# A change to a kernel

A Trainium2 kernel in raw Bass. Each change is traced through the code before it is run; then its result is given, and at the end why.

## The inputs

From the reference program:

~~~python
kernel_name = 'mk_prb_d1_jaxref_r8_9ae71d'
_drawn_inputs = setup_inputs
def setup_inputs(seed: int=0):
    np.random.seed(seed)
    _w = jnp.asarray
    def _L0_attn_setup():
        import jax, jax.numpy as jnp
        import numpy as np
        IN_DIM = 128
        OUT_DIM = 128
        key = jax.random.key(seed)
        ks = jax.random.split(key, 7)
        B, S = (4, 256)
        x = jax.random.normal(ks[0], (B, S, IN_DIM), dtype=jnp.float32)
        s = 1.0 / np.sqrt(IN_DIM)
        Wk = jax.random.uniform(ks[1], (OUT_DIM, IN_DIM), minval=-s, maxval=s, dtype=jnp.float32)
        Wq = jax.random.uniform(ks[2], (OUT_DIM, IN_DIM), minval=-s, maxval=s, dtype=jnp.float32)
        Wv = jax.random.uniform(ks[3], (OUT_DIM, IN_DIM), minval=-s, maxval=s, dtype=jnp.float32)
        bk = jax.random.uniform(ks[4], (OUT_DIM,), minval=-s, maxval=s, dtype=jnp.float32)
        bq = jax.random.uniform(ks[5], (OUT_DIM,), minval=-s, maxval=s, dtype=jnp.float32)
        bv = jax.random.uniform(ks[6], (OUT_DIM,), minval=-s, maxval=s, dtype=jnp.float32)
        return {'x': x, 'Wk': Wk, 'bk': bk, 'Wq': Wq, 'bq': bq, 'Wv': Wv, 'bv': bv}
    _L0_attn_in = _L0_attn_setup()
    def _L0_ffn_setup():
        import jax, jax.numpy as jnp
        import numpy as np
        D_MODEL = 128
        D_HIDDEN = 512
        NUM_BANKS = 16
        NUM_SELECTED = 2
        key = jax.random.key(seed)
        ks = jax.random.split(key, 7)
        s = 0.02
        return {'tensor': jax.random.normal(ks[0], (4, 128, D_MODEL), dtype=jnp.float32), 'Wr': jax.random.normal(ks[1], (D_MODEL, NUM_BANKS), dtype=jnp.float32) * s, 'br': jnp.zeros((NUM_BANKS,), dtype=jnp.float32), 'W1': jax.random.normal(ks[2], (NUM_BANKS, D_MODEL, D_HIDDEN), dtype=jnp.float32) * s, 'b1': jnp.zeros((NUM_BANKS, D_HIDDEN), dtype=jnp.float32), 'W2': jax.random.normal(ks[3], (NUM_BANKS, D_HIDDEN, D_MODEL), dtype=jnp.float32) * s, 'b2': jnp.zeros((NUM_BANKS, D_MODEL), dtype=jnp.float32)}
    _L0_ffn_in = _L0_ffn_setup()
    _d = {'L0_attn_x': _L0_attn_in['x'], 'L0_attn_Wk': _L0_attn_in['Wk'], 'L0_attn_bk': _L0_attn_in['bk'], 'L0_attn_Wq': _L0_attn_in['Wq'], 'L0_attn_bq': _L0_attn_in['bq'], 'L0_attn_Wv': _L0_attn_in['Wv'], 'L0_attn_bv': _L0_attn_in['bv'], 'L0_ffn_Wr': _L0_ffn_in['Wr'], 'L0_ffn_br': _L0_ffn_in['br'], 'L0_ffn_W1': _L0_ffn_in['W1'], 'L0_ffn_b1': _L0_ffn_in['b1'], 'L0_ffn_W2': _L0_ffn_in['W2'], 'L0_ffn_b2': _L0_ffn_in['b2']}
    _x0 = _d['L0_attn_x']
    _d['L0_attn_x'] = jax.random.normal(jax.random.fold_in(jax.random.key(seed), 1), (2, 1024, 128), dtype=_x0.dtype)
    del _x0
    return _d
def setup_inputs(seed=0):
    import zlib
    import numpy as np
    out = dict(_drawn_inputs(seed))
    spreads = {'L0_ffn_br': (0.0, 0.617), 'L0_ffn_b1': (0.0, 0.8), 'L0_ffn_b2': (0.0, 0.621)}
    factors = {'L0_attn_bk': 64.0,
     'L0_attn_bq': 30.672,
     'L0_ffn_Wr': 3.811,
     'L0_ffn_W1': 7.095,
     'L0_ffn_W2': 5.466,
     'L0_attn_Wq': 3.09}
    for name, (base, spread) in spreads.items():
        noise = np.random.default_rng([zlib.crc32(name.encode()), seed]).standard_normal(out[name].shape)
        drawn = base * np.exp(spread * noise) if base else spread * noise
        out[name] = jnp.asarray(drawn.astype(out[name].dtype))
    for name, factor in factors.items():
        out[name] = (out[name] * factor).astype(out[name].dtype)
    return out
~~~

## The kernel

This version passes the check below. Parts that the changes do not touch are left out, as marked.

~~~python
from contextlib import ExitStack
import concourse.bass as bass
from concourse import mybir
ALU = mybir.AluOpType
ACT = mybir.ActivationFunctionType
AX = mybir.AxisListType
F32 = mybir.dt.float32
F16 = mybir.dt.float16
I32 = mybir.dt.int32
P = 128
HUGE = 3.0e38
def attention_and_top2_experts(nc, x, Wk, bk, Wq, bq, Wv, bv, Wr, br, W1, b1, W2, b2, out):
    B, S, D = x.shape
    E = Wr.shape[1]
    HID = W1.shape[2]
    K = 2
    NT = B * S // P
    TB = S // P
    NCH = HID // P
    TILES = K * NT + E - 1
    EPS = 1e-5
    SCALE = float(D) ** -0.5
    G = 4
    NG = NT // G
    assert D == P and HID == NCH * P
    ROW = 2 * D + 4
    W1_HI, W1_LO, KIT_AT = 0, HID, 2 * HID
    W2_HI, W2_LO, SEL, B2F = 0, HID, 2 * HID, (2 * HID + P) // 2
    CF = B2F + D
    KIT = 2 * (CF + 1)
    EW = KIT_AT + KIT
    RAW = 6
    WG = 2
    NST, NHB, NYB = 6, 3, 4
# ... lines 35 to 41 stand in the diff
    with ExitStack() as ctx:
        def sb(name, shape, dt):
            return ctx.enter_context(nc.sbuf_tensor(name, shape, dt))
        def sem(name):
            return ctx.enter_context(nc.semaphore(name))
        xin = sb("xin", [P, NT, D], F32)
        xn = sb("xn", [P, NT, D], F32)
# ... lines 49 to 51 left out
        v = sb("v", [P, NT, D], F32)
        wts = sb("wts", [P, E, EW], F16)
        raw = sb("raw", [P, RAW, 2, HID], F32)
        probsT = sb("probsT", [P, 2, G * P], F32)
        wr = sb("wr", [P, E], F32)
        brb = sb("brb", [P, E], F32)
        bqk = sb("bqk", [P, 2], F32)
        bvb = sb("bvb", [P, D], F32)
        b1rows = sb("b1rows", [P, HID], F32)
        b1parts = sb("b1parts", [P, HID], F16)
# ... lines 62 to 66 left out
        ident = sb("ident", [P, P], F32)
        ident16 = sb("ident16", [P, P], F16)
        causal = sb("causal", [P, P], F32)
        before = sb("before", [P, P], F16)
        ones16 = sb("ones16", [P, P], F16)
        ones = sb("ones", [P, P], F32)
        tileno = sb("tileno", [P, TILES + 1], F32)
        scratch_i = sb("scratch_i", [P, TILES + 1], I32)
# ... lines 75 to 82 left out
        posi = sb("posi", [P, K, NT], I32)
        posr = sb("posr", [P, K, NT], I32)
        slotrow = sb("slotrow", [P, K, NT], I32)
        cnt = sb("cnt", [P, E], I32)
        ntile = sb("ntile", [P, E], I32)
        ntilef = sb("ntilef", [P, E], F32)
        cum = sb("cum", [P, E], F32)
        start = sb("start", [P, E], F32)
        expertf = sb("expertf", [1, TILES + 1], F32)
# ... lines 92 to 105 stand in the diff
        rsum = sb("rsum", [P, NT], F32)
        rinv = sb("rinv", [P, NT], F32)
# ... lines 108 to 110 left out
        stage_w, hid_w, xslot_w, ybuf_w = NST * KIT, NHB * 2 * HID, 3 * 2 * D, NYB * 2 * D
# ... lines 112 to 122 left out
        wqkv = early(3 * D).rearrange("p (n d) -> p n d", n=3)
        wqkvT = early(3 * D).rearrange("p (n d) -> p n d", n=3)
        b1cols = early(E * NCH).rearrange("p (e c) -> p e c", e=E)
        b1sq = early(E * NCH).rearrange("p (e c) -> p e c", e=E)
# ... lines 127 to 133 left out
        pairs = raw[:, 0:4, :, :].rearrange("p r w h -> p (r w h)").rearrange(
            "p (t k d) -> p t k d", k=K, d=D)
        slots_i = slot_space[:, :].bitcast(I32).rearrange(
            "p (t c) -> p t c", t=TILES)
        rows_i = slot_space[:, 0:K * NT * ROW].bitcast(I32).rearrange(
            "p (k t c) -> p k t c", k=K, t=NT)
        wts_f = wts[:, :, :].rearrange("p e c -> p (e c)").bitcast(F32).rearrange("p (e c) -> p e c", e=E)
        stage_f = space[:, 0:stage_w].bitcast(F32).rearrange(
            "p (s c) -> p s c", s=NST)
        wts_i = wts[:, :, :].rearrange("p e c -> p (e c)").bitcast(I32).rearrange("p (e c) -> p e c", e=E)
        stage_i = space[:, 0:stage_w].bitcast(I32).rearrange("p (s c) -> p s c", s=NST)
        pS = [ctx.enter_context(nc.psum_tensor(f"pS{n}", [P, 1024], F32)) for n in range(2)]
        pT = [ctx.enter_context(nc.psum_tensor(f"pT{n}", [P, 512], F32)) for n in range(2)]
        pO = [ctx.enter_context(nc.psum_tensor(f"pO{n}", [P, 512], F32)) for n in range(2)]
# ... lines 148 to 153 stand in the diff
        blank_sent = sem("blank_sent")
        rows_sent = sem("rows_sent")
        slots_in = [sem(f"slots_in{n}") for n in range(NXG)]
# ... lines 157 to 162 left out
        consts = sem("consts")
        pool_step = sem("pool_step")
        dve_step = sem("dve_step")
        wT_done = sem("wT_done")
        wT_copied = sem("wT_copied")
# ... lines 168 to 183 left out
        xbv_done = sem("xbv_done")
        sq_done = sem("sq_done")
# ... lines 186 to 193 stand in the diff
        exp_done = sem("exp_done")
        pt_done = sem("pt_done")
# ... lines 196 to 198 left out
        o_read = sem("o_read")
        xs_done = sem("xs_done")
        xs_copied = sem("xs_copied")
        l1_done = sem("l1_done")
        hi_done = sem("hi_done")
        lo_done = sem("lo_done")
# ... lines 205 to 213 left out
        def high_part(e):
            return wts[:, e, 0:4 * HID].rearrange("p (w a h) -> p w a h", w=2, a=2)[:, :, 0, :]
        def low_part(e):
            return wts[:, e, 0:4 * HID].rearrange("p (w a h) -> p w a h", w=2, a=2)[:, :, 1, :]
# ... lines 218 to 233 stand in the diff
                r = 2 * n % RAW
# ... lines 235 to 247 stand in the diff
                sp.dma_start(slots[:, a:z, :], slots_v[:, a:z, :]).then_inc(slots_in[n], 16)
            sp.wait_ge(expert_done, 1)
            sp.wait_ge(wlo_done, E)
            sp.wait_ge(b2_in, 16)
            for j in range(TILES):
                e = nc.s_assert_within(
                    sp.value_load(expert[0:1, j:j + 1]), 0, E - 1,
                    skip_runtime_bounds_check_because="a count of experts, held to E - 1 by a min")
                if j >= NST:
                    sp.wait_ge(y_done, j - NST + 1)
                sp.dma_start(stage_i[:, j % NST, :],
                             wts_i[:, bass.ds(e, 1), KIT_AT // 2:EW // 2].rearrange("p a c -> p (a c)")).then_inc(staged[j % NST], 16)
            for n in range(NYB):
                sp.wait_ge(y_sent[n], 16 * len(range(n, TILES, NYB)))
            for n in range(NYL):
                sp.dma_start(pairs[:, TYL * n:TYL * n + TYL, :, :],
                             pairs_v[:, TYL * n:TYL * n + TYL, :, :]).then_inc(pairs_in[n], 16)
            for n in range(NYL):
                sp.wait_ge(res_done, n + 1)
                sp.dma_start(out_v[:, TYL * n:TYL * n + TYL, :], xin[:, TYL * n:TYL * n + TYL, :]).then_inc(out_sent, 16)
            sp.wait_ge(out_sent, 16 * NYL)
        @block.gpsimd
        def _(pool):
            made = [0]
            def step(ins):
                made[0] += 1
                ins.then_inc(pool_step, 1)
                pool.wait_ge(pool_step, made[0])
            pool.memset(epsc[:, :], EPS)
# ... lines 277 to 282 stand in the diff
            pool.memset(before[:, :], 1.0)
            for e in range(E):
                pool.memset(rev[:, e, :], float(E - e))
# ... lines 286 to 288 left out
            step(pool.memset(ones[:, :], 1.0))
            pool.affine_select(out=before[:, :], in_=before[:, :], compare_op=ALU.is_gt, fill=0.0,
                               base=0, pattern=[[1, P]], channel_multiplier=-1)
            for k in range(K):
                pool.iota(rows_i[:, k, :, D:D + 2], pattern=[[K * P, NT], [0, 2]], base=k, channel_multiplier=K)
            pool.memset(causal[:, :], 0.0)
            step(pool.iota(scratch_i[:, :], pattern=[[1, TILES + 1]], base=0, channel_multiplier=0))
            pool.tensor_copy(tileno[:, :], scratch_i[:, :])
            pool.affine_select(out=causal[:, :], in_=causal[:, :], compare_op=ALU.is_ge, fill=-HUGE,
# ... lines 298 to 313 stand in the diff
            for t in range(NT):
# ... lines 315 to 320 stand in the diff
                pool.wait_ge(y_done, j + 1)
                pool.indirect_dma_start(pairs_dram, bass.IndirectOffsetOnAxis(ap=slots_i[:, j, D:D + 1], axis=0),
                                        ybuf[:, j % NYB, :], None, bounds_check=NT * P * K - 1,
# ... lines 324 to 339 stand in the diff
                nc.scalar.activation(std[:, G * g:G * g + G], mv[:, G * g:G * g + G, 1], ACT.Sqrt,
                                     bias=epsc[:, :]).then_inc(std_done, 1)
            def xT_copy(g):
                act.wait_ge(xT_done, g + 1)
                nc.scalar.copy(xT[:, G * P * g:G * P * (g + 1)], pT[g % 2][:, :]).then_inc(xT_copied, 1)
            def rows_hi(g):
                act.wait_ge(xn_done, g + 1)
                nc.scalar.copy(rows[:, 0, G * g:G * g + G, 0:D], xn[:, G * g:G * g + G, :]).then_inc(hi_rows, 1)
            for g in range(NG):
# ... lines 349 to 352 left out
            xT_copy(NG - 1)
            rows_hi(NG - 1)
            def squares(e):
# ... lines 356 to 364 stand in the diff
                    nc.scalar.activation(to[:, G * P * g:G * P * (g + 1)], pA(3 * g + n), ACT.Identity,
                                         bias=bqk[:, n:n + 1]).then_inc(proj_copied, 1)
# ... lines 367 to 382 stand in the diff
                if t >= 2:
                    act.wait_ge(pt_done, groups_until(t - 1))
                nc.scalar.activation(probs[:, t % 2, 0:n], pS[t % 2][:, 0:n], ACT.Exp, bias=negm[:, t:t + 1],
                                     scale=SCALE, accum_out=rsum[:, t:t + 1]).then_inc(exp_done, 1)
            def probsT_copy(t):
                u = groups_until(t)
                n = min(t % TB + 1, G) * P
                act.wait_ge(pt_done, u + 1)
# ... lines 391 to 403 stand in the diff
                    act.wait_ge(l1_done, j - 2)
                nc.scalar.copy(xslot[:, j % 3, :], pT[j % 2][:, :].bitcast(F16)[:, 0:2 * D]).then_inc(xs_copied, 1)
# ... lines 406 to 415 left out
        def _(dve):
            made = [0]
            def step(ins):
                made[0] += 1
                ins.then_inc(dve_step, 1)
                dve.wait_ge(dve_step, made[0])
            def moments(g):
                dve.wait_ge(x_in[g], 16)
                for t in range(G * g, G * g + G):
                    ins = dve.bn_stats(stats[:, t, :], xin[:, t, :])
                step(ins)
                for t in range(G * g, G * g + G):
                    ins = dve.bn_aggr(mv[:, t, :], stats[:, t, :])
                ins.then_inc(var_done, 1)
            def normalise(g):
                dve.wait_ge(std_done, g + 1)
                step(dve.reciprocal(rstd[:, G * g:G * g + G], std[:, G * g:G * g + G]))
                for t in range(G * g, G * g + G):
                    ins = dve.tensor_scalar(xn[:, t, :], xin[:, t, :], mv[:, t, 0:1], rstd[:, t:t + 1],
                                            ALU.subtract, ALU.mult)
                ins.then_inc(xn_done, 1)
            def rows_lo(g):
                dve.wait_ge(hi_rows, g + 1)
                step(dve.tensor_tensor(rows[:, 0, G * g:G * g + G, D:2 * D], xn[:, G * g:G * g + G, :],
# ... lines 440 to 445 stand in the diff
                    moments(g + 1)
                normalise(g)
# ... lines 448 to 454 stand in the diff
                return a[:, :, None].broadcast_to([P, E, NT])
            def over_experts(a):
                return a[:, None, :].broadcast_to([P, E, NT])
            def by_token(a):
                return a.rearrange("p e t -> p t e")
            step(dve.tensor_tensor(lg[:, :, :], pO[0][:, 0:NT * E].rearrange("p (t e) -> p e t", e=E),
                                   over_tiles(brb[:, :]), ALU.add))
            step(dve.tensor_reduce(best[:, 0, :], by_token(lg[:, :, :]), AX.X, ALU.max))
            for k, logits in enumerate((lg, lg2)):
                step(dve.tensor_tensor(hit[:, :, :], logits[:, :, :], over_experts(best[:, k, :]), ALU.is_equal))
                step(dve.tensor_tensor(hit[:, :, :], hit[:, :, :], rev[:, :, :], ALU.mult))
                step(dve.tensor_reduce(pick[:, :], by_token(hit[:, :, :]), AX.X, ALU.max))
                step(dve.tensor_tensor(oh[:, k, :, :], rev[:, :, :], over_experts(pick[:, :]), ALU.is_equal))
                if k == 0:
                    step(dve.scalar_tensor_tensor(out=lg2[:, :, :], in0=oh[:, 0, :, :], scalar=-HUGE,
                                                  in1=lg[:, :, :], op0=ALU.mult, op1=ALU.add))
                    step(dve.tensor_reduce(best[:, 1, :], by_token(lg2[:, :, :]), AX.X, ALU.max))
# ... lines 472 to 477 stand in the diff
            def flat(a):
                return a.rearrange("p e t -> p (e t)")
            step(dve.tensor_tensor_scan(flat(incl[:, :, :]), flat(keep[:, :, :]), total, 0.0, ALU.mult, ALU.add))
            step(dve.tensor_tensor(flat(pos[:, :, :]), flat(incl[:, :, :]), total, ALU.subtract))
            step(dve.tensor_tensor(flat(pos[:, :, :]), flat(pos[:, :, :]), rank, ALU.add))
            step(dve.tensor_scalar(cnt[:, :], incl[:, :, NT - 1], float(P - 1), None, ALU.add))
            step(dve.tensor_scalar(ntile[:, :], cnt[:, :], P.bit_length() - 1, None, ALU.logical_shift_right))
            step(dve.tensor_copy(ntilef[:, :], ntile[:, :]))
            step(dve.tensor_tensor_scan(cum[:, :], ones[:, 0:E], ntilef[:, :], 0.0, ALU.mult, ALU.add))
            step(dve.tensor_tensor(start[:, :], cum[:, :], ntilef[:, :], ALU.subtract))
            step(dve.scalar_tensor_tensor(out=pos[:, :, :], in0=over_tiles(start[:, :]), scalar=float(P),
                                          in1=pos[:, :, :], op0=ALU.mult, op1=ALU.add))
            for k in range(K):
                step(dve.tensor_tensor(hit[:, :, :], oh[:, k, :, :], pos[:, :, :], ALU.mult))
                step(dve.tensor_reduce(posk[:, k, :], by_token(hit[:, :, :]), AX.X, ALU.add))
            step(dve.tensor_copy(posi[:, :, :], posk[:, :, :]))
            dve.tensor_scalar(posr[:, :, :], posi[:, :, :], P.bit_length() - 1, None, ALU.logical_shift_right)
            step(dve.tensor_scalar(posi[:, :, :], posi[:, :, :], P - 1, None, ALU.bitwise_and))
            dve.scalar_tensor_tensor(out=slotrow[:, :, :], in0=posi[:, :, :], scalar=float(TILES),
                                     in1=posr[:, :, :], op0=ALU.mult, op1=ALU.add).then_inc(slotrow_done, 1)
            step(dve.tensor_tensor(past[:, :, :], cum[0:1, None, :].broadcast_to([1, TILES + 1, E]),
                                   tileno[0:1, :, None].broadcast_to([1, TILES + 1, E]), ALU.is_le))
            step(dve.tensor_reduce(expertf[:, :], past[:, :, :], AX.X, ALU.add))
            dve.tensor_scalar(expert[:, :], expertf[:, :], float(E - 1), None, ALU.min).then_inc(expert_done, 1)
            dve.wait_ge(ex_done, 1)
# ... lines 503 to 526 stand in the diff
            def row_max(t):
                i = t % TB
                sc = pS[t % 2]
                dve.wait_ge(s_done, t + 1)
                if i:
                    step(dve.tensor_reduce(m0[:, t:t + 1], sc[:, 0:i * P], AX.X, ALU.max))
                step(dve.tensor_tensor_reduce(out=sc[:, i * P:(i + 1) * P], in0=sc[:, i * P:(i + 1) * P],
                                              in1=causal[:, :], scale=1.0, scalar=m0[:, t:t + 1] if i else -HUGE,
                                              op0=ALU.add, op1=ALU.max, accum_out=m1[:, t:t + 1]))
                dve.tensor_scalar(negm[:, t:t + 1], m1[:, t:t + 1], -SCALE, None, ALU.mult).then_inc(max_done, 1)
            def probsT_copy(t):
                if t % TB + 1 > G:
                    n = (t % TB + 1 - G) * P
# ... lines 540 to 542 left out
                    dve.tensor_copy(probsT[:, 1, 0:n], pT[1][:, 0:n]).then_inc(pt_dve, 1)
            def attended(t):
# ... lines 545 to 580 stand in the diff
                if j >= NYB:
                    dve.wait_ge(y_sent[j % NYB], 16 * (j // NYB))
                dve.scalar_tensor_tensor(out=ybuf[:, j % NYB, :], in0=pO[j % 2][:, 0:D],
                                         scalar=stage_f[:, j % NST, CF:CF + 1],
                                         in1=stage_f[:, j % NST, B2F:B2F + D],
                                         op0=ALU.mult, op1=ALU.add).then_inc(y_done, 1)
            for j in range(TILES):
                dve.wait_ge(hi_done, j + 1)
                dve.scalar_tensor_tensor(out=hid[:, j % NHB, 1, :], in0=pA(j), scalar=0.0,
                                         in1=hid[:, j % NHB, 0, :], op0=ALU.max,
                                         op1=ALU.subtract).then_inc(lo_done, 1)
# ... lines 592 to 595 left out
            for n in range(NYL):
                dve.wait_ge(pairs_in[n], 16)
                for k in range(K):
                    for t in range(TYL * n, TYL * n + TYL):
                        ins = dve.scalar_tensor_tensor(out=xin[:, t, :], in0=pairs[:, t, k, :],
                                                       scalar=gate[:, k, t:t + 1], in1=xin[:, t, :],
                                                       op0=ALU.mult, op1=ALU.add)
                    if k == 0:
                        step(ins)
                ins.then_inc(res_done, 1)
# ... lines 606 to 611 stand in the diff
                    pe.wait_ge(xT_copied, g - 1)
                for i in range(G):
                    ins = pe.transpose(pT[g % 2][:, i * P:(i + 1) * P], xn[:, G * g + i, :], ident[:, :])
                ins.then_inc(xT_done, 1)
            def router(g):
                pe.wait_ge(xT_copied, g + 1)
                for t in range(G * g, G * g + G):
                    ins = pe.matmul(pO[0][:, t * E:(t + 1) * E], xT[:, t * P:(t + 1) * P], wr[:, :],
                                    start=True, stop=True)
                ins.then_inc(logits_done, 1)
# ... lines 622 to 634 stand in the diff
                for n in range(3):
                    if 3 * g + n >= 4:
                        pe.wait_ge(proj_copied, 3 * g + n - 3)
                    if n < 2:
                        ins = pe.matmul(pA(3 * g + n), wqkvT[:, n, :], xT[:, cols], start=True, stop=True)
                    else:
                        for i in range(G):
                            t = G * g + i
# ... lines 643 to 651 stand in the diff
                              stop=True).then_inc(ranks_done, 1)
            def scores(t):
                n = (t % TB + 1) * P
                if t >= 2:
                    pe.wait_ge(exp_done, t - 1)
                if t == 0:
                    pe.wait_ge(proj_copied, 3 * NG)
                at = t // TB * S
                for a in range(0, n, 512):
                    z = min(a + 512, n)
                    ins = pe.matmul(pS[t % 2][:, a:z], qT[:, t * P:(t + 1) * P], kT[:, at + a:at + z],
                                    start=True, stop=True)
                ins.then_inc(s_done, 1)
            def probs_transposes(t):
                pe.wait_ge(exp_done, t + 1)
                if t >= 1:
                    pe.wait_ge(pt_act, t)
                    second = sum(u % TB + 1 > G for u in range(t))
                    if second:
                        pe.wait_ge(pt_dve, second)
                for a in range(0, t % TB + 1, G):
                    for j in range(a, min(a + G, t % TB + 1)):
                        ins = pe.transpose(pT[a // G][:, (j - a) * P:(j - a + 1) * P],
                                           probs[:, t % 2, j * P:(j + 1) * P], ident[:, :])
                    ins.then_inc(pt_done, 1)
            def attend(t):
                i = t % TB
# ... lines 679 to 716 stand in the diff
                pe.transpose(to[:, D:2 * D], slots[:, j, D:2 * D], ident16[:, :]).then_inc(xs_done, 1)
            def expert_of(j):
# ... lines 719 to 721 left out
            def result(r, c):
                s = stage[:, r % NST, :]
                y = pO[r % 2][:, 0:D]
# ... lines 725 to 729 left out
            def result_waits(r):
                pe.wait_ge(lo_done, r + 1)
                if r >= 2:
                    pe.wait_ge(y_done, r - 1)
# ... lines 734 to 741 stand in the diff
                    pe.matmul(bank[:, c * P:(c + 1) * P], b1parts[:, c:HID:NCH],
                              stage[:, j % NST, SEL:SEL + P], start=(c == 0), stop=False, skip_group_check=True)
                after = None
                for c in range(NCH):
# ... lines 746 to 750 left out
                    ins = pe.matmul(to, w_lo, x_hi, start=False, stop=(c == NCH - 1), skip_group_check=True)
# ... lines 752 to 760 left out
                ins.then_inc(l1_done, 1)
# ... lines 762 to 768 left out
            pe.wait_ge(b1_done, 1)
            pe.wait_ge(o_read, NT)
# ... lines 771 to 797 left out
~~~

## The check

Each version is built for the chip and then run in the instruction-level simulator with its race detector on. The run must end, and the outputs must be finite and agree with the reference within bounds. A version can fail by a data race, a semaphore race, a deadlock, NaN or inf, wrong values, a read of memory that it has not written, or a refusal by the build. The simulator fills memory that was never written with NaN and refuses most reads of bytes that still belong to an earlier tile.

## Change 1, to the kernel above

~~~diff
--- before.py
+++ after.py
@@ -35,7 +35,7 @@
     XG = 12
     NXG = -(-TILES // XG)
     NYL = 4
-    LEAD = 4
+    SUMS_AT = 3 * D
     TYL = NT // NYL
     slots_dram = nc.dram_tensor("slots_dram", (P * TILES, ROW), F16).ap()
     pairs_dram = nc.dram_tensor("pairs_dram", (NT * P * K, D), F32).ap()
@@ -92,14 +92,13 @@
         expert = sb("expert", [1, TILES + 1], I32)
         sumsq = sb("sumsq", [P, E], F32)
         b1sum = sb("b1sum", [P, E], F32)
-        nrm = sb("nrm", [P, E], F32)
         expo = sb("expo", [P, E], I32)
         expo2 = sb("expo2", [P, E], I32)
         pw = sb("pw", [P, E], I32)
-        inv = sb("inv", [P, E], F32)
         wscale = sb("wscale", [P, E], F32)
         b1s = sb("b1s", [P, 1], F32)
         b1tmp = sb("b1tmp", [P, E], F32)
+        diag = sb("diag", [P, E], F32)
         m0 = sb("m0", [P, NT], F32)
         m1 = sb("m1", [P, NT], F32)
         negm = sb("negm", [P, NT], F32)
@@ -148,6 +147,9 @@
         def pA(n):
             return pS[n % 4 // 2][:, 512 * (n % 2):512 * (n % 2) + 512]
         x_in = [sem(f"x_in{g}") for g in range(NG)]
+        router_in = sem("router_in")
+        proj_in = sem("proj_in")
+        b1cols_in = sem("b1cols_in")
         bias_in = sem("bias_in")
         b2_in = sem("b2_in")
         w_in = [sem(f"w_in{n}") for n in range(E // 2)]
@@ -186,8 +188,11 @@
         b1sum_done = sem("b1sum_done")
         sums_done = sem("sums_done")
         scale_done = sem("scale_done")
-        whi_done = sem("whi_done")
+        whi_act = sem("whi_act")
+        whi_pool = sem("whi_pool")
         wlo_done = sem("wlo_done")
+        b1s_done = sem("b1s_done")
+        b1hi_done = sem("b1hi_done")
         b1_done = sem("b1_done")
         s_done = sem("s_done")
         max_done = sem("max_done")
@@ -218,16 +223,26 @@
         block = ctx.enter_context(nc.Block())
         def groups_until(t):
             return sum(-(-(u % TB + 1) // G) for u in range(t))
-        def high_at(t):
-            return range(0, 3) if t == 0 else range(t + 2, t + 3) if t + 2 < E else range(0)
-        def low_at(t):
-            return range(0, 2) if t == 0 else range(t + 1, t + 2) if t + 1 < E else range(0)
-        def scales_at(t):
-            return [g for g in range(LEAD // WG, E // WG) if WG * g + WG - 1 - LEAD == t]
+        SQUARES = {4: (6, 7), 5: (8, 9), 6: (10,), 7: (11,), 8: (12, 13), 10: (14, 15)}
+        SCALES = {-1: (0, 1, 2), 5: (3,), 6: (4,), 8: (5,), 9: (6,), 11: (7,)}
+        HIGH = {0: (2, 3), 1: (4, 5), 5: (6,), 6: (7, 8), 7: (9,), 8: (10, 11)}
+        LOW = {0: (0,), 1: (1, 2), 2: (3, 4), 3: (5,), 6: (6, 7), 7: (8,), 8: (9, 10), 9: (11,), 10: (12,),
+               11: (13,), 12: (14,), 13: (15,)}
+        POOL_HIGH = (0, 1, 12, 13, 14, 15)
         @block.sync
         def _(sp):
-            for g in range(NG):
+            def load_x(g):
                 sp.dma_start(xin[:, G * g:G * g + G, :], x_v[:, G * g:G * g + G, :]).then_inc(x_in[g], 16)
+            load_x(0)
+            load_x(1)
+            sp.dma_start(wr[:, :], Wr).then_inc(router_in, 16)
+            load_x(2)
+            sp.dma_start(brb[:, :], br.rearrange("(a e) -> a e", a=1).broadcast_to([P, E])).then_inc(router_in, 16)
+            load_x(3)
+            for n, w in enumerate((Wq, Wk, Wv)):
+                sp.dma_start(wqkv[:, n, :], w).then_inc(proj_in, 16)
+            sp.dma_start(bqk[:, 0:1], bq.rearrange("(p a) -> p a", a=1)).then_inc(proj_in, 16)
+            sp.dma_start(bqk[:, 1:2], bk.rearrange("(p a) -> p a", a=1)).then_inc(proj_in, 16)
             def load_weights(n):
                 if 2 * n >= RAW:
                     sp.wait_ge(wlo_done, 2 * n - RAW + 2)
@@ -235,13 +250,18 @@
                 sp.dma_start(raw[:, r:r + 2, 0, :], w1_v[:, 2 * n:2 * n + 2, :]).then_inc(w_in[n], 16)
                 sp.dma_start(raw[:, r:r + 2, 1, :], w2_v[:, 2 * n:2 * n + 2, :]).then_inc(w_in[n], 16)
             load_weights(0)
+            sp.dma_start(b1cols[:, :, :], b1.rearrange("e (p c) -> p e c", p=P)).then_inc(b1cols_in, 16)
+            load_weights(1)
+            load_weights(2)
+            sp.dma_start(bvb[:, :], bv.rearrange("(a d) -> a d", a=1).broadcast_to([P, D])).then_inc(bias_in, 16)
             sp.wait_ge(blank_made, 1)
+            for at in (0, 32):
+                sp.dma_start(b1rows[at:at + E, :], b1).then_inc(bias_in, 16)
             sp.dma_start(slots_v, blank[:, None, :].broadcast_to([P, TILES, ROW])).then_inc(blank_sent, 16)
-            for n in range(1, E // 2):
+            sp.dma_start(wts_f[:, :, KIT_AT // 2 + B2F:KIT_AT // 2 + B2F + D],
+                         b2.rearrange("(a e) d -> a e d", a=1).broadcast_to([P, E, D])).then_inc(b2_in, 16)
+            for n in range(RAW // 2, E // 2):
                 load_weights(n)
-                if n == 2:
-                    sp.dma_start(wts_f[:, :, KIT_AT // 2 + B2F:KIT_AT // 2 + B2F + D],
-                                 b2.rearrange("(a e) d -> a e d", a=1).broadcast_to([P, E, D])).then_inc(b2_in, 16)
             sp.wait_ge(rows_sent, 16 * K * NT)
             for n in range(NXG):
                 a, z = XG * n, min(XG * n + XG, TILES)
@@ -277,6 +297,7 @@
             step(pool.memset(ident[:, :], 0.0))
             pool.affine_select(out=ident[:, :], in_=ident[:, :], compare_op=ALU.not_equal, fill=1.0,
                                base=0, pattern=[[-1, P]], channel_multiplier=1).then_inc(ident_made, 1)
+            pool.memset(b1rows[:, :], 0.0)
             step(pool.memset(blank[:, :], 0.0))
             pool.iota(blank[:, :].bitcast(I32)[:, D:D + 1], pattern=[[0, 1]], base=1 << 20,
                       channel_multiplier=0).then_inc(blank_made, 1)
@@ -298,16 +319,26 @@
                                base=0, pattern=[[-1, P]], channel_multiplier=1)
             pool.tensor_copy(ident16[:, :], ident[:, :]).then_inc(consts, 1)
             pool.memset(b1parts[:, :], 0.0)
+            step(pool.tensor_copy(diag[:, :], ident[:, 0:E]))
+            pool.tensor_tensor(diag[:, :], diag[:, :], ident[:, 32:32 + E], ALU.add).then_inc(consts, 1)
             sel = wts[:, :, KIT_AT + SEL:KIT_AT + SEL + P]
             step(pool.memset(sel, 0.0))
             for half in range(2):
                 step(pool.affine_select(out=sel, in_=sel, compare_op=ALU.not_equal, fill=1.0,
                                         base=-32 * half, pattern=[[-1, E], [0, P]], channel_multiplier=1))
-            pool.wait_ge(bias_in, 16 * 11)
+            def high(n):
+                e = POOL_HIGH[n]
+                pool.wait_ge(scale_done, e // WG + 1)
+                pool.tensor_scalar(high_part(e), raw[:, e % RAW, :, :], wscale[:, e:e + 1], None,
+                                   ALU.mult).then_inc(whi_pool, 1)
+            pool.wait_ge(bias_in, 16 * 3)
             for g in range(NG):
                 pool.wait_ge(xn_done, g + 1)
-                for t in range(G * g, G * g + G):
-                    pool.tensor_tensor(xin[:, t, :], xin[:, t, :], bvb[:, :], ALU.add).then_inc(xbv_done, 1)
+                here = slice(G * g, G * g + G)
+                pool.tensor_tensor(xin[:, here, :], xin[:, here, :], bvb[:, None, :].broadcast_to([P, G, D]),
+                                   ALU.add).then_inc(xbv_done, 1)
+            for n in range(2):
+                high(n)
             pool.wait_ge(blank_sent, 16)
             pool.wait_ge(rows_done, NG)
             pool.wait_ge(slotrow_done, 1)
@@ -315,6 +346,8 @@
                 for k in range(K):
                     pool.indirect_dma_start(slots_dram, bass.IndirectOffsetOnAxis(ap=slotrow[:, k, t:t + 1], axis=0),
                                             rows[:, k, t, :], None).then_inc(rows_sent, 16)
+            for n in range(2, len(POOL_HIGH)):
+                high(n)
             for n in range(NXG):
                 pool.wait_ge(slots_in[n], 16)
             for j in range(TILES):
@@ -324,16 +357,6 @@
                                         oob_is_err=False).then_inc(y_sent[j % NYB], 16)
         @block.scalar
         def _(act):
-            act.dma_start(wr[:, :], Wr).then_inc(bias_in, 16)
-            act.dma_start(brb[:, :], br.rearrange("(a e) -> a e", a=1).broadcast_to([P, E])).then_inc(bias_in, 16)
-            act.dma_start(bqk[:, 0:1], bq.rearrange("(p a) -> p a", a=1)).then_inc(bias_in, 16)
-            act.dma_start(bqk[:, 1:2], bk.rearrange("(p a) -> p a", a=1)).then_inc(bias_in, 16)
-            act.dma_start(bvb[:, :], bv.rearrange("(a d) -> a d", a=1).broadcast_to([P, D])).then_inc(bias_in, 16)
-            act.dma_start(b1rows[0:E, :], b1).then_inc(bias_in, 16)
-            act.dma_start(b1rows[32:32 + E, :], b1).then_inc(bias_in, 16)
-            act.dma_start(b1cols[:, :, :], b1.rearrange("e (p c) -> p e c", p=P)).then_inc(bias_in, 16)
-            for n, w in enumerate((Wq, Wk, Wv)):
-                act.dma_start(wqkv[:, n, :], w).then_inc(bias_in, 16)
             act.wait_ge(ident_made, 1)
             def std_of(g):
                 act.wait_ge(var_done, g + 1)
@@ -356,9 +379,11 @@
                 act.wait_ge(w_in[e // 2], 32)
                 nc.scalar.activation(low_part(e), raw[:, e % RAW, :, :], ACT.Square, scale=16.0,
                                      accum_out=sumsq[:, e:e + 1]).then_inc(sq_done, 1)
+            squares(0)
+            squares(1)
             act.wait_ge(wT_done, 1)
             nc.scalar.copy(wqkvT[:, :, :], pO[1][:, 0:3 * D].rearrange("p (n d) -> p n d", n=3)).then_inc(wT_copied, 1)
-            act.wait_ge(bias_in, 16 * 11)
+            act.wait_ge(proj_in, 16 * 5)
             for g in range(NG):
                 for n, to in enumerate((qT, kT)):
                     act.wait_ge(proj_done, 3 * g + n + 1)
@@ -367,16 +392,16 @@
                 act.wait_ge(proj_done, 3 * g + 3)
                 nc.scalar.copy(v[:, G * g:G * g + G, :],
                                pA(3 * g + 2).rearrange("p (t d) -> p t d", t=G)).then_inc(proj_copied, 1)
-                if g < NG - 1:
-                    for e in range(2 * g, min(2 * g + 2, LEAD)):
-                        squares(e)
+                if g < 2:
+                    squares(2 * g + 2)
+                    squares(2 * g + 3)
             act.wait_ge(gap_done, 1)
             nc.scalar.activation(ex[:, :, :], ex[:, :, :], ACT.Exp)
             nc.scalar.activation(gap[:, :], gap[:, :], ACT.Exp).then_inc(ex_done, 1)
             def high(e):
                 act.wait_ge(scale_done, e // WG + 1)
                 nc.scalar.activation(high_part(e), raw[:, e % RAW, :, :], ACT.Copy,
-                                     scale=wscale[:, e:e + 1]).then_inc(whi_done, 1)
+                                     scale=wscale[:, e:e + 1]).then_inc(whi_act, 1)
             def softmax(t):
                 n = (t % TB + 1) * P
                 act.wait_ge(max_done, t + 1)
@@ -391,13 +416,19 @@
                 if t >= 1:
                     act.wait_ge(o_done, t)
                 nc.scalar.copy(probsT[:, 0, 0:n], pT[0][:, 0:n]).then_inc(pt_act, 1)
+            softmax(0)
+            softmax(1)
             for t in range(NT):
-                softmax(t)
-                if t + LEAD < E:
-                    squares(t + LEAD)
                 probsT_copy(t)
-                for e in high_at(t):
+                for e in SQUARES.get(t, ()):
+                    squares(e)
+                if t + 2 < NT:
+                    softmax(t + 2)
+                for e in HIGH.get(t, ()):
                     high(e)
+            act.wait_ge(b1s_done, 1)
+            nc.scalar.activation(b1parts[0:32 + E, :], b1rows[0:32 + E, :], ACT.Copy,
+                                 scale=b1s[0:32 + E, :]).then_inc(b1hi_done, 1)
             def xs_copy(j):
                 act.wait_ge(xs_done, j + 1)
                 if j >= 3:
@@ -440,6 +471,22 @@
                                        rows[:, 0, G * g:G * g + G, 0:D], ALU.subtract))
                 dve.tensor_copy(rows[:, 1, G * g:G * g + G, 0:2 * D],
                                 rows[:, 0, G * g:G * g + G, 0:2 * D]).then_inc(rows_done, 1)
+            def b1_norms():
+                dve.wait_ge(b1cols_in, 16)
+                step(dve.tensor_tensor(b1sq[:, :, :], b1cols[:, :, :], b1cols[:, :, :], ALU.mult))
+                step(dve.tensor_reduce(b1sum[:, :], b1sq[:, :, :], AX.X, ALU.add))
+                dve.tensor_scalar(b1sum[:, :], b1sum[:, :], 2.0 ** -120, None, ALU.max).then_inc(b1sum_done, 1)
+            def scales(g):
+                s = slice(WG * g, WG * g + WG)
+                dve.wait_ge(sums_done, g + 1)
+                step(dve.tensor_scalar(expo[:, s], pO[1][:, SUMS_AT:SUMS_AT + WG].bitcast(I32), 1, None, ALU.logical_shift_right))
+                step(dve.tensor_scalar(expo2[:, s], expo[:, s], float(127 << 22), None, ALU.add))
+                step(dve.tensor_scalar(pw[:, s], expo2[:, s], 0xFF << 23, None, ALU.bitwise_and))
+                dve.tensor_scalar(wscale[:, s].bitcast(I32), pw[:, s], -1.0, float((254 + 13) << 23), ALU.mult,
+                                  ALU.add).then_inc(scale_done, 1)
+                dve.scalar_tensor_tensor(out=wts_f[:, s, KIT_AT // 2 + CF], in0=pw[:, s].bitcast(F32),
+                                         scalar=2.0 ** -26, in1=pw[:, s].bitcast(F32),
+                                         op0=ALU.mult, op1=ALU.mult)
             moments(0)
             for g in range(NG):
                 if g + 1 < NG:
@@ -448,7 +495,8 @@
                 if g:
                     rows_lo(g - 1)
             rows_lo(NG - 1)
-            dve.wait_ge(bias_in, 16 * 11)
+            b1_norms()
+            dve.wait_ge(router_in, 32)
             dve.wait_ge(consts, 1)
             dve.wait_ge(logits_done, NG)
             def over_tiles(a):
@@ -472,6 +520,7 @@
             dve.tensor_tensor(chosen[:, :, :], oh[:, 0, :, :], oh[:, 1, :, :], ALU.add).then_inc(chosen_done, 1)
             dve.tensor_tensor(ex[:, :, :], lg[:, :, :], over_experts(best[:, 0, :]), ALU.subtract)
             dve.tensor_tensor(gap[:, :], best[:, 1, :], best[:, 0, :], ALU.subtract).then_inc(gap_done, 1)
+            scales(0)
             dve.wait_ge(ranks_done, 1)
             rank = pO[0][:, 0:E * NT]
             total = pO[0][:, E * NT:2 * E * NT]
@@ -503,24 +552,11 @@
             step(dve.tensor_reduce(exsum[:, :], by_token(ex[:, :, :]), AX.X, ALU.add))
             step(dve.reciprocal(gate[:, 0, :], exsum[:, :]))
             dve.tensor_tensor(gate[:, 1, :], gate[:, 0, :], gap[:, :], ALU.mult)
-            def b1_norms():
-                step(dve.tensor_tensor(b1sq[:, :, :], b1cols[:, :, :], b1cols[:, :, :], ALU.mult))
-                dve.tensor_reduce(b1sum[:, :], b1sq[:, :, :], AX.X, ALU.add).then_inc(b1sum_done, 1)
-            def scales(g):
-                s = slice(WG * g, WG * g + WG)
-                dve.wait_ge(sums_done, g + 1)
-                step(dve.tensor_scalar(nrm[:, s], pO[1][:, 0:WG], 2.0 ** -120, None, ALU.max))
-                step(dve.tensor_scalar(expo[:, s], nrm[:, s].bitcast(I32), 23, None, ALU.logical_shift_right))
-                step(dve.tensor_scalar(expo2[:, s], expo[:, s], 127.0, None, ALU.add))
-                step(dve.tensor_scalar(pw[:, s], expo2[:, s], 1, 23, ALU.logical_shift_right,
-                                       ALU.logical_shift_left))
-                step(dve.reciprocal(inv[:, s], pw[:, s].bitcast(F32)))
-                dve.tensor_scalar(wscale[:, s], inv[:, s], 2.0 ** 13, None, ALU.mult).then_inc(scale_done, 1)
-                dve.scalar_tensor_tensor(out=wts_f[:, s, KIT_AT // 2 + CF], in0=pw[:, s].bitcast(F32),
-                                         scalar=2.0 ** -26, in1=pw[:, s].bitcast(F32),
-                                         op0=ALU.mult, op1=ALU.mult)
             def low(e):
-                dve.wait_ge(whi_done, e + 1)
+                if e in POOL_HIGH:
+                    dve.wait_ge(whi_pool, POOL_HIGH.index(e) + 1)
+                else:
+                    dve.wait_ge(whi_act, sum(a not in POOL_HIGH for a in range(e + 1)))
                 dve.wait_ge(scale_done, e // WG + 1)
                 dve.scalar_tensor_tensor(out=low_part(e), in0=raw[:, e % RAW, :, :], scalar=wscale[:, e:e + 1],
                                          in1=high_part(e), op0=ALU.mult, op1=ALU.subtract).then_inc(wlo_done, 1)
@@ -545,36 +581,34 @@
                 dve.wait_ge(exp_done, t + 1)
                 step(dve.reciprocal(rinv[:, t:t + 1], rsum[:, t:t + 1]))
                 dve.wait_ge(o_done, t + 1)
-                dve.wait_ge(xbv_done, t + 1)
-                dve.scalar_tensor_tensor(out=xin[:, t, :], in0=pO[0][:, 0:D], scalar=rinv[:, t:t + 1],
+                dve.wait_ge(xbv_done, t // G + 1)
+                dve.scalar_tensor_tensor(out=xin[:, t, :], in0=pO[t % 2][:, 0:D], scalar=rinv[:, t:t + 1],
                                          in1=xin[:, t, :], op0=ALU.mult, op1=ALU.add).then_inc(o_read, 1)
-            b1_norms()
-            for g in range(LEAD // WG):
-                scales(g)
+            def b1_factors():
+                dve.wait_ge(consts, 2)
+                step(dve.tensor_tensor(b1tmp[0:32 + E, :], wscale[0:32 + E, :], diag[0:32 + E, :], ALU.mult))
+                dve.tensor_reduce(b1s[0:32 + E, :], b1tmp[0:32 + E, :], AX.X, ALU.add).then_inc(b1s_done, 1)
+            scales(1)
+            scales(2)
             row_max(0)
+            row_max(1)
             for t in range(NT):
-                if t + 1 < NT:
-                    row_max(t + 1)
+                for g in SCALES.get(t, ()):
+                    scales(g)
                 probsT_copy(t)
-                attended(t)
-                for g in scales_at(t):
-                    scales(g)
-                for e in low_at(t):
+                if t + 2 < NT:
+                    row_max(t + 2)
+                if t:
+                    attended(t - 1)
+                for e in LOW.get(t, ()):
                     low(e)
-            hi_b, lo_b = b1parts[0:E, :], b1parts[32:32 + E, :]
-            for at in (0, 32):
-                dve.tensor_tensor(b1tmp[at:at + E, :], wscale[at:at + E, :], ident[at:at + E, at:at + E], ALU.mult)
-            step(dve.memset(b1s[:, :], 0.0))
-            for at in (0, 32):
-                ins = dve.tensor_reduce(b1s[at:at + E, :], b1tmp[at:at + E, :], AX.X, ALU.add)
-            step(ins)
-            for at in (0, 32):
-                ins = dve.tensor_scalar(b1rows[at:at + E, :], b1rows[at:at + E, :], b1s[at:at + E, :], None, ALU.mult)
-            step(ins)
-            step(dve.tensor_copy(hi_b, b1rows[0:E, :]))
-            step(dve.tensor_copy(lo_b, b1rows[32:32 + E, :]))
-            step(dve.tensor_tensor(b1rows[32:32 + E, :], b1rows[32:32 + E, :], lo_b, ALU.subtract))
-            dve.tensor_copy(lo_b, b1rows[32:32 + E, :]).then_inc(b1_done, 1)
+                if t == max(SCALES):
+                    b1_factors()
+            dve.wait_ge(b1hi_done, 1)
+            dve.scalar_tensor_tensor(out=b1parts[32:32 + E, :], in0=b1rows[32:32 + E, :],
+                                     scalar=b1s[32:32 + E, :], in1=b1parts[32:32 + E, :], op0=ALU.mult,
+                                     op1=ALU.subtract).then_inc(b1_done, 1)
+            attended(NT - 1)
             def y_of(j):
                 dve.wait_ge(l2_done, j + 1)
                 dve.wait_ge(staged[j % NST], 16 * (j // NST + 1))
@@ -606,6 +640,14 @@
         @block.tensor
         def _(pe):
             pe.wait_ge(ident_made, 1)
+            def weight_sums(g):
+                pe.wait_ge(sq_done, WG * (g + 1))
+                pe.wait_ge(b1sum_done, 1)
+                if g:
+                    pe.wait_ge(scale_done, g)
+                s = slice(WG * g, WG * g + WG)
+                pe.matmul(pO[1][:, SUMS_AT:SUMS_AT + WG], ones[:, :], sumsq[:, s], start=True, stop=False)
+                pe.matmul(pO[1][:, SUMS_AT:SUMS_AT + WG], ones[:, :], b1sum[:, s], start=False, stop=True).then_inc(sums_done, 1)
             def x_transposes(g):
                 pe.wait_ge(xn_done, g + 1)
                 if g >= 2:
@@ -622,13 +664,16 @@
             for g in range(NG):
                 x_transposes(g)
                 if g == 1:
-                    pe.wait_ge(bias_in, 16 * 11)
+                    pe.wait_ge(router_in, 32)
                 if g:
                     router(g - 1)
+            pe.wait_ge(proj_in, 16 * 5)
             for n in range(3):
                 ins = pe.transpose(pO[1][:, n * D:(n + 1) * D], wqkv[:, n, :], ident[:, :])
             ins.then_inc(wT_done, 1)
             router(NG - 1)
+            pe.wait_ge(consts, 1)
+            weight_sums(0)
             pe.wait_ge(wT_copied, 1)
             for g in range(NG):
                 cols = slice(G * P * g, G * P * (g + 1))
@@ -643,9 +688,10 @@
                             ins = pe.matmul(pA(3 * g + 2)[:, i * D:(i + 1) * D], xT[:, t * P:(t + 1) * P],
                                             wqkvT[:, 2, :], start=True, stop=True)
                     ins.then_inc(proj_done, 1)
+                if g in (1, 2):
+                    weight_sums(g)
                 if g == 1:
                     pe.wait_ge(chosen_done, 1)
-                    pe.wait_ge(consts, 1)
                     m = chosen[:, :, :].rearrange("p e t -> p (e t)")
                     pe.matmul(pO[0][:, 0:E * NT], before[:, :], m, start=True, stop=True)
                     pe.matmul(pO[0][:, E * NT:2 * E * NT], ones16[:, :], m, start=True,
@@ -679,38 +725,30 @@
                 pe.wait_ge(pt_act, t + 1)
                 if i + 1 > G:
                     pe.wait_ge(pt_dve, sum(u % TB + 1 > G for u in range(t + 1)))
-                if t:
-                    pe.wait_ge(o_read, t)
-                else:
+                if t >= 2:
+                    pe.wait_ge(o_read, t - 1)
+                if t == 0:
                     pe.wait_ge(slotrow_done, 1)
                 for j in range(i + 1):
-                    ins = pe.matmul(pO[0][:, 0:D], probsT[:, j // G, j % G * P:(j % G + 1) * P],
+                    ins = pe.matmul(pO[t % 2][:, 0:D], probsT[:, j // G, j % G * P:(j % G + 1) * P],
                                     v[:, t // TB * TB + j, :], start=(j == 0), stop=(j == i))
                 ins.then_inc(o_done, 1)
-            def weight_sums(g):
-                pe.wait_ge(sq_done, WG * (g + 1))
-                pe.wait_ge(b1sum_done, 1)
-                if g:
-                    pe.wait_ge(scale_done, g)
-                s = slice(WG * g, WG * g + WG)
-                pe.matmul(pO[1][:, 0:WG], ones[:, :], sumsq[:, s], start=True, stop=False)
-                pe.matmul(pO[1][:, 0:WG], ones[:, :], b1sum[:, s], start=False, stop=True).then_inc(sums_done, 1)
-            for g in range(LEAD // WG):
-                weight_sums(g)
             scores(0)
             scores(1)
+            probs_transposes(0)
+            scores(2)
             for t in range(NT):
-                probs_transposes(t)
-                if t + 2 < NT:
-                    scores(t + 2)
+                if t + 1 < NT:
+                    probs_transposes(t + 1)
                 attend(t)
-                for g in scales_at(t):
+                if t + 3 < NT:
+                    scores(t + 3)
+                for g in SCALES.get(t + 1, ()):
                     weight_sums(g)
             def slot_transposes(j):
-                pe.wait_ge(slots_in[j // XG], 16)
-                if j >= 2:
-                    pe.wait_ge(xs_copied, j - 1)
-                else:
+                if j % XG == 0:
+                    pe.wait_ge(slots_in[j // XG], 16)
+                if j < 2:
                     pe.wait_ge(pt_act, NT)
                 to = pT[j % 2][:, :].bitcast(F16)
                 pe.transpose(to[:, 0:D], slots[:, j, 0:D], ident16[:, :])
@@ -734,8 +772,6 @@
             def hidden(j, e, r):
                 pe.wait_ge(xs_copied, j + 1)
                 pe.wait_ge(staged[j % NST], 16 * (j // NST + 1))
-                if j >= 4:
-                    pe.wait_ge(lo_done, j - 3)
                 bank = pA(j)
                 x_hi, x_lo = xslot[:, j % 3, 0:D], xslot[:, j % 3, D:2 * D]
                 for c in range(NCH):
~~~

### Trace

**1. The diff, hunk by hunk.**
- Constants: `LEAD` goes; `SUMS_AT = 3 * D` = 384, a column in `pO[1]`.
- Buffers: `nrm` and `inv` go, `diag` comes.
- Semaphores: `router_in`, `proj_in`, `b1cols_in`; `whi_act` and `whi_pool` for `whi_done`; `b1s_done`, `b1hi_done`.
- Tables `SQUARES`, `SCALES`, `HIGH`, `LOW`, `POOL_HIGH` replace the schedule functions.
- SP issues all the loads that ACT issued, in a new order.
- Pool: zeroes `b1rows`, builds `diag`, adds `bvb` by group, does `high` for six experts.
- ACT: squares 0 to 5 earlier, softmax two tiles ahead, writes `b1parts`.
- DVE: `b1_norms` and `scales` move up; `scales(0)` follows `gap_done`; exponent arithmetic changes; `attended` lags by one and reads `pO[t % 2]`.
- PE: `weight_sums` moves up and is called before and inside the projection loop; `attend` alternates `pO`; later waits are thinned.

**2. Sizes.** `x` is (2, 1024, 128), so NT = 16, TB = 8, G = 4, NG = 4. E = 16 and WG = 2, giving eight scale groups.

**3. Inputs.** `router_in` gets two DMAs, and its waits ask 32. `proj_in` gets three weights and two biases, and its waits ask 80. `b1cols_in` gets one and is asked for 16. `bias_in` gets `bvb` and two `b1rows` loads, and Pool asks 48. Each wait asks for the full total, so partial DMA completions cannot satisfy it early.

**4. `b1rows` and `diag`.** Are partitions 16 to 31 of `b1rows` written before ACT reads 0 to 47? `pool.memset(b1rows[:, :], 0.0)` precedes the stepped `blank` memset, and SP waits for `blank_made` before loading rows 0 to 15 and 32 to 47. `diag` is one at e = p and at e = p − 32, so `b1s` picks the right scale on both halves. DVE waits `consts` at 2 before reading it. Closed.

**5. High and low counts.** ACT makes experts 2 to 11 in order; Pool makes 0, 1, 12 to 15. `low(2)` asks `whi_act` for 1, `low(11)` asks for 10, and `low(12)` asks `whi_pool` for 3. These agree with the `HIGH` and `POOL_HIGH` lists.

**6. Raw slots.** `load_weights(3)` asks `wlo_done` for 2, met by `low(1)` at t = 1; experts 6 and 7 are squared at t = 4. `load_weights(7)` asks for 10, met by `low(9)` at t = 8; experts 14 and 15 are squared at t = 10. No cycle there.

**7. First `weight_sums`.** `weight_sums(0)` on PE waits `sq_done` 2 and `b1sum_done` 1. ACT runs `squares(0)` and `squares(1)` before waiting for `wT_done`, and DVE runs `b1_norms()` after `rows_lo(NG - 1)`, needing only `b1cols_in` further. Neither needs a projection, so PE gets through.

Is its bank free, though? It writes `pO[1][:, 384:386]` before `pe.wait_ge(wT_copied, 1)`, while ACT may still copy `pO[1][:, 0:3 * D]`. The Trainium skill's PSUM page says that a TensorE write and a ScalarE read of one bank and quadrant collide even at disjoint columns. No printed wait orders the pair. This is a possible bank conflict, dependent on timing.

**8. The projection loop, g = 0.** PE issues groups 0, 1 and 2, raising `proj_done` to 3. ACT copies them out, then runs `squares(2)` and `squares(3)`, so `sq_done` reaches 4.

**9. g = 1.** PE issues groups 3 to 5, and `proj_done` reaches 6. Then `if g in (1, 2): weight_sums(g)` runs `weight_sums(1)`: `sq_done` 4 and `scale_done` 1. Who gives `scale_done` 1? DVE runs `scales(0)` right after the `gap_done` increment, and that needs only router logits, `sums_done` 1 and constants. It is met. PE then waits `chosen_done`, also met, and raises `ranks_done`. ACT, past its g = 1 copies, does `squares(4)` and `squares(5)`, so `sq_done` reaches 6.

**10. g = 2.** PE issues groups 6 to 8, and `proj_done` reaches 9. Then `weight_sums(2)` waits `sq_done` 6, which is met, and by `if g: pe.wait_ge(scale_done, g)` waits `scale_done` 2. Who raises it to 2? Each `scales` call increments once, so the second call is needed, `scales(1)`.

**11. Where is `scales(1)`?** The DVE calls are `scales(0)` after `gap_done`, then `scales(1)` and `scales(2)` just before `row_max(0)`, then the loop over `SCALES`. Between the first and second stands `dve.wait_ge(ranks_done, 1)`, met in step 9, then the position arithmetic, then `dve.wait_ge(ex_done, 1)`.

**12. Who raises `ex_done`?** ACT does, by `nc.scalar.activation(gap[:, :], gap[:, :], ACT.Exp).then_inc(ex_done, 1)`. That line stands after ACT's whole `for g in range(NG)` projection loop. At g = 3 the loop waits `act.wait_ge(proj_done, 3 * g + n + 1)`, which for n = 0 is 10.

**13. Who raises `proj_done` to 10?** PE does, by its first matmul of g = 3, queued behind `weight_sums(2)` of g = 2. PE runs its queue in order and cannot pass the wait. So:
- PE holds at `scale_done` ≥ 2 with the value 1;
- DVE holds at `ex_done` ≥ 1 with the value 0;
- ACT holds at `proj_done` ≥ 10 with the value 9.

Could a hidden line break the ring? Every `scales` call and the lines around it are printed, the ACT order from the projection loop to `ex_done` is printed, and the PE loop from g = 1 on is printed. The omitted ranges lie elsewhere. The ring does not depend on any duration.

**14. Were the old counts free of it?** Formerly all `weight_sums` stood after the projection loop, so ACT could finish its copies and raise `ex_done`. The move into the loop fits `scales(0)`, placed early, but not `scales(1)`, left behind the exponentials.

**15. Remaining places, briefly.** `scales(6)` at t = 9 reads `pO[1][:, 384:386]` while `attend(9)` may write `pO[1][:, 0:128]`; `attend(9)` waits only `pt_act` 10 and `o_read` 8, neither of which follows that read. `weight_sums(6)` after `attend(8)` may meet `attended(7)` likewise. These are bank-sharing doubts, and both lie beyond the stop. The exponent arithmetic shifts the fp32 bits right by 1, adds 127 << 22 and masks 0xFF << 23, which yields a power of two near the root; 254 + 13 minus its exponent gives the scaled inverse. That closes as a value.

**16. Weighing.** The ring of steps 10 to 13 is met on every schedule, within the projections. The conflict of step 7 comes earlier but only on some timings, since the ACT copy may well finish while PE runs `router(NG - 1)` or waits for `b1sum_done`; and its columns are disjoint. The forecast is a hang: PE, DVE and ACT wait on each other for ever, in the third projection group.

Verdict before the run: it deadlocks (chance of passing: 3 in 100).

### Result

The version failed with a data race.

~~~text
PsumBankConflict: PSUM bank conflict (core 0): PE WRITE(pO1) and the earlier Activation READ(pO1) both use PSUM bank 7, partitions 0-31, and nothing orders them: the earlier instruction is Activation instruction #15 and engine PE is only synchronized with Activation instructions through #14.
Prior Instruction I-1077 : ACT TensorCopy wait:S[wT_done]>=1 out=[dt.float32@space_set+384:[[4742, 128], [1, 384]]] in=[dt.float32@pO1_set:[[512, 128], [1, 384]]]  update:S[wT_copied]++1
Current Instruction I-2400 :  PE Matmult wait:S[b1sum_done]>=1 out=[dt.float32@pO1_set+384:[[512, 128], [1, 2]]] in=[dt.float32@sumsq_set:[[16, 128], [1, 2]], dt.float32@ones_set:[[128, 128], [1, 128]]] start_tensor_calc=True stop_tensor_calc=False tile_size=(128, 128) tile_position=(0, 0) 
~~~

## Trying a fix

Step 7 found it: PE I-2400, `weight_sums(0)`, against Activation I-1077, its read of `pO[1]`. The `wT_copied` wait must come first. Same slip: later `scales` against `attend`, `weight_sums` against `attended`. The ring of steps 10 to 13 needs `scales(1)` before the `ex_done` wait.

~~~diff
--- before.py
+++ after.py
@@ -549,4 +549,5 @@
             step(dve.tensor_reduce(expertf[:, :], past[:, :, :], AX.X, ALU.add))
             dve.tensor_scalar(expert[:, :], expertf[:, :], float(E - 1), None, ALU.min).then_inc(expert_done, 1)
+            scales(1)
             dve.wait_ge(ex_done, 1)
             step(dve.tensor_reduce(exsum[:, :], by_token(ex[:, :, :]), AX.X, ALU.add))
@@ -589,5 +590,4 @@
                 step(dve.tensor_tensor(b1tmp[0:32 + E, :], wscale[0:32 + E, :], diag[0:32 + E, :], ALU.mult))
                 dve.tensor_reduce(b1s[0:32 + E, :], b1tmp[0:32 + E, :], AX.X, ALU.add).then_inc(b1s_done, 1)
-            scales(1)
             scales(2)
             row_max(0)
@@ -674,6 +674,6 @@
             router(NG - 1)
             pe.wait_ge(consts, 1)
+            pe.wait_ge(wT_copied, 1)
             weight_sums(0)
-            pe.wait_ge(wT_copied, 1)
             for g in range(NG):
                 cols = slice(G * P * g, G * P * (g + 1))
@@ -730,4 +730,6 @@
                 if t == 0:
                     pe.wait_ge(slotrow_done, 1)
+                if t % 2:
+                    pe.wait_ge(scale_done, sum(len(gs) for at, gs in SCALES.items() if at <= t))
                 for j in range(i + 1):
                     ins = pe.matmul(pO[t % 2][:, 0:D], probsT[:, j // G, j % G * P:(j % G + 1) * P],
@@ -745,4 +747,5 @@
                     scores(t + 3)
                 for g in SCALES.get(t + 1, ()):
+                    pe.wait_ge(o_read, t)
                     weight_sums(g)
             def slot_transposes(j):
~~~

The moved wait orders the first pair. `scales(1)` needs only `weight_sums(1)`, so `scale_done` 2 no longer depends on the fourth projection group. In the loop, `o_read` at t covers `attended(t - 1)`, which precedes the awaited `scales`; `attend(9)` and `attend(11)` ask `scale_done` for 7 and 8, whose sums PE has already issued. No new ring appears. The thinned waits in the expert phase rest on left-out lines and remain the main risk. Chance of passing: 80 in 100.

The patched version passed the check.

The run confirms that the patched version passes, not on a chip, and tests no hunk alone. The patch cures the fault by ordering. It gives up `weight_sums(0)` overlapping the `wqkvT` copy. The `o_read` waits at t = 5 and 7 add order that `attend` already gave for `pO[1]`; the new wait in `attend` is needed only for t = 9 and 11. The thinned expert-phase waits, which the forecast left to unprinted lines, raised no fault.

## Why change 1 failed

The deciding rule is in both the message and the Trainium skill's PSUM page: two engines need an order per bank and 32-partition quadrant, disjoint columns included. Moving the sums to column 384 keeps them off the transposed weights but does not remove the conflict. Before change 1, `weight_sums` ran after the projection loop, hence after the `wT_copied` wait.

On a chip, an overlap raises `PSUM_COLLISION`, and colliding reads mostly return wrong data; whether the two overlap in time there was not run.

The trace in hindsight. Step 7 found the exact pair, but step 16 demoted it: "The conflict of step 7 comes earlier but only on some timings, since the ACT copy may well finish". It assumed that the race detector needs an actual overlap; step 7's "dependent on timing" holds for a collision on a chip, not for the check. The check fails accesses that nothing orders, and step 7 had already said no printed wait orders them. Step 16's appeal to disjoint columns contradicts the rule that step 7 cited.

The ring of steps 10 to 13 holds in the code, but lies after this write; no run reached it. The patched version lacks it: `scales(1)` stands before `dve.wait_ge(ex_done, 1)`, so `weight_sums(2)` can stay in the projection loop.

Step 15's doubts are likewise unordered pairs in the printed code, and no run reported them. The patched version closes them with a `scale_done` wait in `attend` for odd t and `pe.wait_ge(o_read, t)` before the later sums.

To carry over. When an access is moved earlier into a PSUM bank and quadrant that another engine still uses, find the wait that orders the two, whatever the columns. Under a race detector, an unordered pair met before a certain hang decides the result.
